# A change to a kernel

A Trainium2 kernel in raw Bass. Each change is traced through the code before it is run; then its result is given, and at the end why.

## The inputs

From the reference program:

~~~python
kernel_name = 'mk_vit_tower_d1_tok_img512_r4_a8257f'
~~~

The reference program's inputs, by name, type and shape:

~~~text
x: float32 [64, 3, 224, 224]
L0_tok_W: float32 [128, 2352]
L0_tok_b: float32 [128]
L0_tok_class_token: float32 [1, 128]
L0_tok_pos_embed: float32 [65, 128]
L0_attn_w_qkv: float32 [384, 128]
L0_attn_w_agg: float32 [128, 128]
L0_attn_b_agg: float32 [128]
L0_ffn_router_w: float32 [128, 4]
L0_ffn_router_b: float32 [4]
L0_ffn_enc_w1: float32 [4, 128, 256]
L0_ffn_enc_b1: float32 [4, 256]
L0_ffn_enc_w2: float32 [4, 256, 256]
L0_ffn_enc_b2: float32 [4, 256]
L0_ffn_enc_g: float32 [4, 256]
L0_ffn_enc_beta: float32 [4, 256]
L0_ffn_attn_in_w: float32 [4, 256, 768]
L0_ffn_attn_in_b: float32 [4, 768]
L0_ffn_attn_out_w: float32 [4, 256, 256]
L0_ffn_attn_out_b: float32 [4, 256]
L0_ffn_lstm_wi_f: float32 [4, 256, 1024]
L0_ffn_lstm_wh_f: float32 [4, 256, 1024]
L0_ffn_lstm_b_f: float32 [4, 1024]
L0_ffn_lstm_wi_b: float32 [4, 256, 1024]
L0_ffn_lstm_wh_b: float32 [4, 256, 1024]
L0_ffn_lstm_b_b: float32 [4, 1024]
L0_ffn_sig_w1: float32 [4, 512, 256]
L0_ffn_sig_b1: float32 [4, 256]
L0_ffn_sig_w2: float32 [4, 256, 256]
L0_ffn_sig_b2: float32 [4, 256]
L0_ffn_tan_w1: float32 [4, 512, 256]
L0_ffn_tan_b1: float32 [4, 256]
L0_ffn_tan_w2: float32 [4, 256, 256]
L0_ffn_tan_b2: float32 [4, 256]
L0_ffn_dec_w1: float32 [4, 256, 256]
L0_ffn_dec_b1: float32 [4, 256]
L0_ffn_dec_w2: float32 [4, 256, 128]
L0_ffn_dec_b2: float32 [4, 128]
L0_ffn_dec_g: float32 [4, 128]
L0_ffn_dec_beta: float32 [4, 128]
~~~

## The kernel

This version passes the check below. Parts that the changes do not touch are left out, as marked.

~~~python
from contextlib import ExitStack
import concourse.bass as bass
from concourse import mybir
F32 = mybir.dt.float32
F16 = mybir.dt.float16
I32 = mybir.dt.int32
ALU = mybir.AluOpType
ACT = mybir.ActivationFunctionType
AX = mybir.AxisListType
ds = bass.ds
P = 128
IMAGES, CHANNELS, GRID, PATCH = 64, 3, 8, 28
ROWS = CHANNELS * PATCH
SIDE = GRID * PATCH
SEQ = GRID * GRID + 1
TOKENS = IMAGES * SEQ
HID = 128
D = 256
KD = D // P
EXPERTS = 4
HEAD = 16
EPS = 1e-5
BASE = 4
SCALE = HEAD ** -0.5
GROUP = 4
UNIT = GROUP * SEQ
WIDE = 416
WSTEPS = TOKENS // WIDE
# ... lines 29 to 35 stand in the diff
assert WSTEPS * WIDE == TOKENS and (WSTEPS - DEPTH) % RING == 0
def semaphores(nc, ctx, tag=""):
    made = []
    def sem(name):
        made.append(ctx.enter_context(nc.semaphore(tag + name)))
        return made[-1]
    return sem, made
def open_block(nc, ctx, made):
# ... lines 44 to 49 left out
    ctx.callback(clear)
# ... lines 51 to 64 left out
def make_identity(pool, tile, zeroed, done):
    pool.memset(tile[:, :], 0.0).then_inc(zeroed, 1)
    pool.wait_ge(zeroed, BASE + 1)
    pool.affine_select(out=tile[:, :], in_=tile[:, :], compare_op=ALU.not_equal, fill=1.0, base=0,
                       pattern=[[-1, P]], channel_multiplier=1).then_inc(done, 1)
def tokens_stage(nc, ps, io, h0, ident):
    XI = 4
# ... lines 72 to 75 left out
    SPLIT = ((0, 32), (32, 64), (64, ROWS))
# ... lines 77 to 79 left out
        sb = lambda name, shape: ctx.enter_context(nc.sbuf_tensor(name, shape, F32))
        sem, made = semaphores(nc, ctx)
# ... lines 82 to 87 left out
        bias = sb("tok_bias", [P, 1])
# ... lines 89 to 91 left out
        consts, w_in = sem("consts_loaded"), sem("w_loaded")
        id_zero, id_done = sem("id_zeroed"), sem("id_done")
        turned, kept, padded = sem("w_turned"), sem("w_kept"), sem("rows_padded")
        packed_act, packed_dve = sem("packed_by_act"), sem("packed_by_dve")
        summed, stored, cls_done = sem("tok_summed"), sem("tok_stored"), sem("cls_done")
# ... lines 97 to 211 left out
        sb = lambda name, shape: ctx.enter_context(nc.sbuf_tensor(tag + name, shape, F32))
        sem, made = semaphores(nc, ctx, tag)
# ... lines 214 to 223 left out
        inverted, normed, spilled = sem("inverted"), sem("normed"), sem("spilled")
# ... lines 225 to 297 left out
class Attention:
    UNITS = IMAGES // GROUP
    HALF = 4
    CLS = 32
    def __init__(self, nc, ctx, make_sem, tag, C, split=False):
        sb = lambda name, shape, dt=F32: ctx.enter_context(nc.sbuf_tensor(tag + name, shape, dt))
        self.split = split
        self.passes = PASSES if split else ((0, 0),)
        sem = lambda name: make_sem(tag + name)
        self.C, self.NH = C, P // HEAD
        self.steps = GROUP * C
        self.TURN = 3 if self.steps > 4 else 2
        self.WEIGH = self.TURN + 1
# ... lines 311 to 314 left out
        self.km = sb("km", [P, 2, self.NH, SEQ])
        self.qc = sb("qc", [P, 2, GROUP, self.CLS])
        self.v = sb("v", [SEQ, 2 * GROUP, C * 4, 4, HEAD])
        self.p = sb("p", [P, 4, self.HALF + 1, SEQ])
        self.pt = sb("pt", [SEQ, GROUP, C, self.NH, SEQ])
        self.o = sb("o", [P, 2, C, UNIT])
        self.mx = sb("mx", [P, 2, self.HALF + 1])
        self.sm = sb("sm", [P, 4, self.HALF + 1])
        self.ri = sb("ri", [P, 4, self.HALF + 1])
# ... lines 324 to 336 left out
        self.after = [self.order[s * per:(s + 1) * per] for s in range(self.steps)]
    def place(self, s):
        return s % self.steps // self.C, s % self.C
    def slots(self, s):
        return self.HALF + (s % self.steps < self.C)
    def run(self, eng, base, unit):
        unit(base, 0, 0, True, False)
        with eng.Fori(0, self.UNITS // 2 - 1) as i:
            for r in range(2):
                unit(base + i * 2 + 1 + r, i * 2 + 1 + r, 1 - r, False, False)
        unit(base + self.UNITS - 1, self.UNITS - 1, 1, False, True)
    def pool_setup(self, pool):
        pool.memset(self.v[:, :, :, :, :], 0.0).then_inc(self.v_zeroed, 1)
        pool.memset(self.mask[:, :], 1.0).then_inc(self.mask_done, 1)
        pool.wait_ge(self.mask_done, BASE + 1)
        pool.affine_select(out=self.mask[:, :], in_=self.mask[:, :], compare_op=ALU.is_ge, fill=0.0, base=0,
                           pattern=[[-HEAD, self.CLS]], channel_multiplier=1).then_inc(self.mask_done, 1)
        pool.wait_ge(self.mask_done, BASE + 2)
        pool.affine_select(out=self.mask[:, :], in_=self.mask[:, :], compare_op=ALU.is_ge, fill=0.0, base=HEAD - 1,
                           pattern=[[HEAD, self.CLS]], channel_multiplier=-1).then_inc(self.mask_done, 1)
        pool.wait_ge(self.mask_done, BASE + 3)
    def pool_run(self, pool, base):
        C, n, NP = self.C, self.steps, self.pieces
        def mask_keys(unit, par, s, start):
            b, c = self.place(s)
            pool.wait_ge(self.piece_kept, BASE + unit * NP + self.index["k", c] + 1)
            pool.wait_ge(self.scored, BASE + unit * n + (0 if start else s - 1))
            if s < C:
                pool.tensor_tensor(
                    self.qc[:, s % 2],
                    self.q[:, par, c, 0:UNIT:SEQ].unsqueeze(2).broadcast_to([P, GROUP, self.CLS]),
                    self.mask[:, :].unsqueeze(1).broadcast_to([P, GROUP, self.CLS]), ALU.mult).then_inc(self.class_masked, 1)
            pool.tensor_tensor(
                self.km[:, s % 2],
                self.k[:, par, c, b * SEQ:(b + 1) * SEQ].unsqueeze(1).broadcast_to([P, self.NH, SEQ]),
                self.mask[:, 0:self.NH].unsqueeze(2).broadcast_to([P, self.NH, SEQ]), ALU.mult).then_inc(self.keys_masked, 1)
        def norm(unit, s):
            pool.wait_ge(self.inverted, BASE + unit * n + s)
            v, k = (s - 1) % 4, self.slots(s - 1)
            pool.tensor_tensor(self.p[:, v, 0:k], self.p[:, v, 0:k],
                               self.ri[:, v, 0:k].unsqueeze(2).broadcast_to([P, k, SEQ]),
                               ALU.mult).then_inc(self.normed, 1)
        def unit_(unit, at, par, first, last):
            for s in range(n):
                if s + 1 < n:
                    mask_keys(unit, par, s + 1, False)
                elif not last:
                    mask_keys(unit + 1, 1 - par, 0, False)
                if s or not first:
                    norm(unit, s)
        mask_keys(base, 0, 0, True)
        self.run(pool, base, unit_)
        norm(base + self.UNITS, 0)
    def pe_piece(self, pe, ps, w_in, unit, par, idx):
        C = self.C
        kind, m = self.order[idx]
        bank = ps[:, 6 + idx % 2, :]
# ... lines 394 to 435 left out
        def unit_(unit, at, par, first, last):
            issued = 0
            for s in range(n):
                b, c = self.place(s)
                g = unit * n + s
                pe.wait_ge(self.piece_kept, BASE + unit * NP + self.index["q", c] + 1)
                pe.wait_ge(self.keys_masked, BASE + g + 1)
                pe.wait_ge(self.shifted, BASE + unit * n + (max(s - 1, 0) if first else s - 1))
                if s < C:
                    pe.wait_ge(self.class_masked, BASE + unit * C + c + 1)
                    for b_ in range(GROUP):
                        pe.matmul(ps[b_ * self.CLS:(b_ + 1) * self.CLS, s % 2, self.HALF * SEQ:(self.HALF + 1) * SEQ],
                                  self.qc[:, s % 2, b_, :], self.k[:, par, c, b_ * SEQ:(b_ + 1) * SEQ],
                                  start=True, stop=True)
                for a in range(2):
                    mm = pe.matmul(ps[64 * a:64 * a + 64, s % 2, 0:self.HALF * SEQ],
                                   self.q[:, par, c, b * SEQ + 1:(b + 1) * SEQ],
                                   self.km[:, s % 2, self.HALF * a:self.HALF * (a + 1), :], start=True, stop=True)
                mm.then_inc(self.scored, 1)
                behind(unit, par, s, first, (unit + 1) * NP + issued)
                for piece in [] if last else self.after[s]:
                    idx = self.index[piece]
                    issued = idx + 1
                    pe.wait_ge(self.x_copied, BASE + unit + 2)
                    pe.wait_ge(self.piece_kept, BASE + (unit + 1) * NP + idx - 1)
                    pe.wait_ge(self.out_kept, BASE + (unit if first or s >= self.WEIGH else unit - 1) * C)
                    self.pe_piece(pe, ps, w_in, unit + 1, 1 - par, idx)
# ... lines 463 to 480 left out
        src = self.p[:, v % 4]
# ... lines 482 to 502 left out
    def dve_run(self, dve, base, ps, src, extra=None):
# ... lines 504 to 520 left out
        def unit_(unit, at, par, first, last):
            for s in range(n):
                g = unit * n + s
                if s == 0 and not last:
                    take(unit + 1, at + 1, 1 - par, unit)
                dve.wait_ge(self.scored, BASE + g + 1)
                outputs = extra is not None and s == self.steps - 2 and not first
                k = self.slots(s)
                scores = ps[:, s % 2, 0:k * SEQ].rearrange("p (h k) -> p h k", k=SEQ)
                dve.tensor_reduce(self.mx[:, s % 2, 0:k], scores, AX.X, ALU.max).then_inc(self.maxed, 1)
                dve.wait_ge(self.maxed, BASE + g + 1)
                dve.wait_ge(self.turned, BASE + unit * n + (max(s - 3, 0) if first else s - 3))
                dve.tensor_tensor(self.p[:, s % 4, 0:k], scores,
                                  self.mx[:, s % 2, 0:k].unsqueeze(2).broadcast_to([P, k, SEQ]),
                                  ALU.subtract).then_inc(self.shifted, 1)
                if outputs:
                    dve.wait_ge(self.out_kept, BASE + unit * self.C)
                if s or not first:
                    sums(unit, s)
                if outputs:
                    extra(at)
# ... lines 542 to 548 left out
    def act_piece(self, act, ps, bias_q, factor, unit, par, idx):
        C = self.C
        kind, m = self.order[idx]
        act.wait_ge(self.piece_done, BASE + unit * self.pieces + idx + 1)
        bank = ps[:, 6 + idx % 2, :]
# ... lines 554 to 565 left out
    def act_run(self, act, base, ps, bias_q, bias_o, store_o, factor=1.0):
# ... lines 567 to 588 left out
        def unit_(unit, at, par, first, last):
            for s in range(n):
                if s >= self.TURN or not first:
                    keep_turned(unit, s)
                act.wait_ge(self.shifted, BASE + unit * n + s + 1)
                k = self.slots(s)
                act.activation(self.p[:, s % 4, 0:k], self.p[:, s % 4, 0:k], ACT.Exp, scale=SCALE).then_inc(self.exped, 1)
                if s >= self.WEIGH or not first:
                    keep_weighed(unit, par, s)
                if 0 <= s - self.TURN < C:
                    keep_class(unit, s)
                if s == self.WEIGH and not first:
                    outputs(unit, at)
                for piece in [] if last else self.after[s]:
                    self.act_piece(act, ps, bias_q, factor, unit + 1, 1 - par, self.index[piece])
        for idx in range(self.pieces):
            self.act_piece(act, ps, bias_q, factor, base, 0, idx)
        self.run(act, base, unit_)
        end = base + self.UNITS
        for s in range(self.WEIGH):
            if s < self.TURN:
# ... lines 610 to 615 stand in the diff
        sem, made = semaphores(nc, ctx)
        att = Attention(nc, ctx, sem, "a1_", 1)
        rows = sb("a1_rows", [P, 4, HID])
        cols = sb("a1_cols", [P, 4, P])
        bias = sb("a1_bias", [P, 1])
        loaded, turned, kept = sem("a1_loaded"), sem("a1_w_turned"), sem("a1_w_kept")
        block = open_block(nc, ctx, made)
        w_in, w_out = cols[:, 0:3, :].rearrange("p a b -> p (a b)").unsqueeze(1).unsqueeze(1), cols[:, 3:4, :]
        @block.sync
        def _(sp):
            sp.dma_start(rows[:, 0:3, :], io["w_qkv"].rearrange("(a p) d -> p a d", p=P)).then_inc(loaded, 16)
            sp.dma_start(rows[:, 3, :], io["w_agg"]).then_inc(loaded, 16)
            sp.dma_start(bias[:, :], io["b_agg"].rearrange("(p a) -> p a", a=1)).then_inc(loaded, 16)
        @block.gpsimd
        def _(pool):
            att.pool_setup(pool)
# ... lines 632 to 646 left out
        def _(act):
            def store(at, m, bank, b):
# ... lines 649 to 654 left out
        sb = lambda name, shape: ctx.enter_context(nc.sbuf_tensor(name, shape, F32))
        ident = sb("ident", [P, P])
# ... lines 657 to 665 left out
def experts_stage(nc, ps, io, z2_dram, x_dram, peak_dram):
    with ExitStack() as ctx:
        sb = lambda name, shape: ctx.enter_context(nc.sbuf_tensor(name, shape, F32))
        sem, made = semaphores(nc, ctx)
        ident = sb("x_ident", [P, P])
        z = sb("x_z", [P, TOKENS])
        h = sb("x_h", [P, KD, TOKENS])
        xo = sb("x_out", [P, SEQ, KD, IMAGES])
# ... lines 674 to 682 left out
        w_in = ctx.enter_context(nc.sbuf_tensor("w_in", [P, KD, 2, 3 * D], F16))
# ... lines 684 to 690 left out
        factor = sb("x_factor", [P, 1])
        w_out = sb("w_out", [P, KD, D])
# ... lines 693 to 696 left out
        in_b = sb("in_b", [P, 3 * KD])
        out_b = sb("out_b", [P, KD])
        mean = sb("x_mean", [P, P])
        eps = sb("x_eps", [P, 1])
        h1 = sb("x_h1", [P, 2, KD, WIDE])
        hc = sb("x_hc", [P, RING, KD, WIDE])
# ... lines 703 to 709 stand in the diff
            sem("x_" + n) for n in ("gained", "measured", "most_turned", "most_shared", "sizing", "w_high", "w_low")]
        SIZING = 6
# ... lines 712 to 717 left out
        squared, varied, rooted, inverted, h_ready = (sem("x_squared"), sem("x_varied"), sem("x_rooted"),
                                                      sem("x_inverted"), sem("x_h_ready"))
        saved = sem("x_saved")
        block = open_block(nc, ctx, made)
# ... lines 722 to 744 left out
        def _(pool):
            make_identity(pool, ident, id_zero, id_done)
            pool.memset(mean[:, :], 1.0 / D).then_inc(ones, 1)
# ... lines 748 to 751 left out
            att.pool_setup(pool)
            with pool.Fori(0, EXPERTS) as e:
                def body(k, slot, live):
                    par = slot % 2
                    if live(2):
                        pool.wait_ge(inverted, BASE + e * STEPS + k - 1)
                        pool.tensor_tensor(h[:, :, ds((k - 2) * WIDE, WIDE)], hc[:, (slot - 2) % RING],
# ... lines 759 to 765 stand in the diff
            pe.wait_ge(id_done, BASE + 1)
            pe.wait_ge(consts, BASE + 16 * len(VECTORS))
            pe.transpose(ps[:, 0, 0:EXPERTS * NVEC], vec_rows[:, :],
                         ident[0:EXPERTS * NVEC, 0:EXPERTS * NVEC]).then_inc(vec_turned, 1)
            pe.wait_ge(z_in, BASE + 16)
            with pe.Fori(0, EXPERTS) as e:
# ... lines 772 to 776 left out
                for m in range(3 * KD):
                    for k in range(KD):
                        mm = pe.matmul(ps[:, 6, m:m + 1], raw_in[:, k, m * P:(m + 1) * P], vec[:, at + k:at + k + 1],
                                       start=(k == 0), stop=(k == KD - 1))
                mm.then_inc(prep_sums, 1)
                pe.wait_ge(prep_step, BASE + e * PREP + 3)
                for m in range(KD):
                    for k in range(KD):
                        mm = pe.matmul(ps[:, 7, m:m + 1], raw_out[:, k, m * P:(m + 1) * P],
# ... lines 786 to 792 left out
                def body(k, slot, live):
                    par = slot % 2
                    at = e * STEPS + k
                    if live(0):
                        pe.wait_ge(h1_kept, BASE + at * KD)
                        for m in range(KD):
                            pe.matmul(ps[:, m, 0:WIDE], w1[:, m * P:(m + 1) * P], z[:, ds(k * WIDE, WIDE)],
                                      start=True, stop=True).then_inc(h1_done, 1)
                    if live(1):
                        pe.wait_ge(h1_kept, BASE + at * KD)
                        pe.wait_ge(h2_kept, BASE + (at - 1) * KD)
                        for m in range(KD):
                            for kk in range(KD):
                                mm = pe.matmul(ps[:, 2 + m, 0:WIDE], w2[:, kk, m * P:(m + 1) * P], h1[:, 1 - par, kk, :],
                                               start=(kk == 0), stop=(kk == KD - 1))
                            mm.then_inc(h2_done, 1)
                    if live(2):
                        pe.wait_ge(squared, BASE + at - 1)
                        pe.wait_ge(rooted, BASE + at - 2)
                        for kk in range(KD):
                            mm = pe.matmul(ps[:, 4, 0:WIDE], mean[:, :], sq[:, par, kk, :],
                                           start=(kk == 0), stop=(kk == KD - 1))
# ... lines 815 to 821 stand in the diff
            for at, k in VECTORS.values():
                dve.tensor_copy(vec_all[:, :, at:at + k],
                                ps[:, 0, EXPERTS * at:EXPERTS * (at + k)].rearrange("p (e k) -> p e k", k=k)).then_inc(vec_kept, 1)
            dve.wait_ge(vec_kept, BASE + len(VECTORS))
            with dve.Fori(0, EXPERTS) as e:
                V = {name: vec[:, at:at + k] for name, (at, k) in VECTORS.items()}
                b = e * PREP
                dve.wait_ge(att.out_kept, BASE + e * att.UNITS * KD)
                dve.wait_ge(raw_loaded, BASE + (e + 1) * 64)
                dve.tensor_copy(vec[:, :], vec_all[:, ds(e, 1), :].rearrange("p a v -> p (a v)")).then_inc(prep_step, 1)
                dve.tensor_reduce(row_sum[:, :], raw_w2[:, :, :], AX.X, ALU.add).then_inc(prep_step, 1)
                dve.wait_ge(prep_sums, BASE + e * 3 + 2)
                dve.wait_ge(prep_step, BASE + b + 2)
                dve.tensor_tensor(in_b[:, :], ps[:, 6, 0:3 * KD], V["in_b"], ALU.add).then_inc(prep_step, 1)
# ... lines 836 to 850 left out
                dve.tensor_tensor(out_b[:, :], ps[:, 7, 0:KD], V["out_b"], ALU.add).then_inc(prep_step, 1)
# ... lines 852 to 866 left out
                def body(k, slot, live):
                    par = slot % 2
                    at = e * STEPS + k
                    if live(1):
                        if live(RING + 1):
                            dve.wait_ge(h_ready, BASE + at - RING)
                        for m in range(KD):
                            dve.wait_ge(h2_done, BASE + (at - 1) * KD + m + 1)
                            dve.tensor_scalar(hc[:, (slot - 1) % RING, m, :], ps[:, 2 + m, 0:WIDE], b2c[:, m:m + 1], None,
                                              ALU.add).then_inc(h2_kept, 1)
                    if live(2):
# ... lines 878 to 880 left out
                        dve.reciprocal(rs[:, par, :], sd[:, par, :]).then_inc(inverted, 1)
                wide_steps(dve, body)
                dve.wait_ge(w_high, BASE + e + 1)
                for k in range(KD):
                    op = dve.scalar_tensor_tensor(out=w_in[:, k, 1, :], in0=raw_in[:, k, :], scalar=w_scale[:, 0:1],
                                                  in1=w_in[:, k, 0, :], op0=ALU.mult, op1=ALU.subtract)
# ... lines 887 to 896 stand in the diff
                              ("in_b", "attn_in_b"), ("out_b", "attn_out_b")):
                at, k = VECTORS[name]
                act.dma_start(vec_rows[EXPERTS * at:EXPERTS * (at + k), :],
                              io[key].rearrange("e (k p) -> (e k) p", p=P)).then_inc(consts, 16)
            with act.Fori(0, EXPERTS) as e:
                act.wait_ge(prepared, BASE + e + 1)
                at = VECTORS["b1"][0]
                def body(k, slot, live):
                    par = slot % 2
                    at_ = e * STEPS + k
                    if live(0):
                        for m in range(KD):
# ... lines 909 to 911 left out
                            act.activation(h1[:, par, m, :], ps[:, m, 0:WIDE], ACT.Relu,
                                           bias=vec[:, at + m:at + m + 1]).then_inc(h1_kept, 1)
# ... lines 914 to 918 left out
                    if live(2):
                        act.wait_ge(varied, BASE + at_ - 1)
                        if live(4):
                            act.wait_ge(inverted, BASE + at_ - 3)
                        act.activation(sd[:, par, :], ps[:, 4, 0:WIDE], ACT.Sqrt, bias=eps[:, 0:1]).then_inc(rooted, 1)
                wide_steps(act, body)
                act.wait_ge(sizing, BASE + (e + 1) * SIZING)
                act.activation(w_in[:, :, 0, :], raw_in[:, :, :], ACT.Identity, scale=w_scale[:, 0:1]).then_inc(w_high, 1)
                act.wait_ge(saved, BASE + e * 16)
# ... lines 928 to 935 stand in the diff
    COLUMNS = ((0, 0, 2 * D), (2 * D, 3 * D, D), (3 * D, 2 * D, D))
    TRIPS = (SEQ - 1) // 2
    GROUPS = EXPERTS * 2
    MATRICES = GROUPS * 2
    STAGES = 4
    UNITS = IMAGES // GROUP
    with ExitStack() as ctx:
        sb = lambda name, shape, dt=F32: ctx.enter_context(nc.sbuf_tensor(name, shape, dt))
        sem, made = semaphores(nc, ctx)
        ident = sb("l_ident", [P, P])
        ones = sb("l_ones", [3, P])
        peak = sb("l_peak", [P, EXPERTS, UNITS])
        w = sb("l_w", [P, EXPERTS, 2, 2 * KD, 2, G4], F16)
        bias = sb("l_bias", [P, EXPERTS, G4])
        x = sb("l_x", [P, 2, EXPERTS, KD, IMAGES])
# ... lines 951 to 966 left out
        scale = sb("l_scale", [P, GROUPS, 2])
# ... lines 968 to 972 left out
        x_in, x_high, x_low = sem("l_x_in"), sem("l_x_high"), sem("l_x_low")
        measured, most_turned, most_shared, sizing, scaled, w_high, w_low = [
            sem("l_" + n) for n in ("measured", "most_turned", "most_shared", "sizing", "scaled", "w_high", "w_low")]
        summed, biased, gated, ig_done, fc_done, cell_done, squashed, h_done, turned, h_high, h_low = [
            sem("l_" + n) for n in ("summed", "biased", "gated", "ig_done", "fc_done", "cell_done", "squashed",
                                    "h_done", "turned", "h_high", "h_low")]
# ... lines 979 to 1240 left out
def head_stage(nc, ps, io, h1_dram, z2_dram, mem_dram, out):
    TC = 5
    W = TC * IMAGES
    CHUNKS = SEQ // TC
    BLOCKS = -(-W // P)
    WT = BLOCKS * P
    with ExitStack() as ctx:
        sb = lambda name, shape, dt=F32: ctx.enter_context(nc.sbuf_tensor(name, shape, dt))
        sem, made = semaphores(nc, ctx)
        ident = sb("h_ident", [P, P])
        h1 = sb("h_h1", [P, TOKENS])
        z2s = sb("h_z2s", [P, SEQ + 1, IMAGES])
        PLACE, at = {}, 0
# ... lines 1254 to 1259 left out
        NW = len(PLACE)
# ... lines 1261 to 1269 left out
        factor = sb("h_factor", [P, EXPERTS, NW])
# ... lines 1271 to 1319 left out
        out_done, vec_turned, vec_kept = sem("h_out_done"), sem("h_vec_turned"), sem("h_vec_kept")
        block = open_block(nc, ctx, made)
        E = EXPERTS
# ... lines 1323 to 1609 left out
                dve.tensor_reduce(squares[:, :, e], sq[:, :, :], AX.X, ALU.add).then_inc(S["summed"], 1)
# ... lines 1611 to 1634 left out
                dve.tensor_tensor(weight[:, :, :], inverse[:, :, :], share[:, :, :], ALU.mult).then_inc(S["weighed"], 1)
# ... lines 1636 to 1749 left out
def vit_tower(nc, inputs, out):
    first = dict(x="x", tok_W="L0_tok_W", tok_b="L0_tok_b", cls="L0_tok_class_token", pos="L0_tok_pos_embed",
                 w_qkv="L0_attn_w_qkv", w_agg="L0_attn_w_agg", b_agg="L0_attn_b_agg")
    experts = {name[len("L0_ffn_"):]: ap for name, ap in inputs.items() if name.startswith("L0_ffn_")}
    scratch = lambda name, *shape: nc.dram_tensor(name, shape, F32).ap()
# ... lines 1755 to 1757 left out
    peak = scratch("peak_scratch", P, EXPERTS * IMAGES // GROUP)
# ... lines 1759 to 1783 left out
    (shape, dtype), = _OUTS
# ... lines 1785 to 1788 left out
~~~

## The check

Each version is built for the chip and then run in the instruction-level simulator with its race detector on. The run must end, and the outputs must be finite and agree with the reference within bounds. A version can fail by a data race, a semaphore race, a deadlock, NaN or inf, wrong values, a read of memory that it has not written, or a refusal by the build. The simulator fills memory that was never written with NaN and refuses most reads of bytes that still belong to an earlier tile.

## Change 1, to the kernel above

~~~diff
--- before.py
+++ after.py
@@ -29,7 +29,7 @@
 PASSES = ((0, 0), (1, 0), (0, 1))
 TOP = 2.0 ** 13
 TINY = 2.0 ** -50
-NORMED = TOP / 16
+NORMED = TOP / 32
 EXPONENT = 0x7F800000
 DEPTH = 2
 RING = 4
@@ -610,6 +610,369 @@
                 keep_turned(end, s)
             keep_weighed(end, 0, s)
         outputs(end, self.UNITS)
+class ImageAttention:
+    UNITS = IMAGES // GROUP
+    KEYS = SEQ - 1
+    PAIRS = 4
+    CLS = 32
+    TURN, WEIGH, KEEP = 3, 4, 5
+    def __init__(self, nc, ctx, make_sem, tag):
+        sb = lambda name, shape, dt=F32: ctx.enter_context(nc.sbuf_tensor(tag + name, shape, dt))
+        K = self.KEYS
+        self.x0 = sb("x0", [P, 2, KD, IMAGES], F16)
+        self.x32 = sb("x32", [P, KD, GROUP, K])
+        self.x = sb("x", [P, 2, 2, KD, GROUP, K], F16)
+        self.q0 = sb("q0", [P, self.UNITS, KD, GROUP])
+        self.v0 = sb("v0", [P, KD, IMAGES])
+        self.q = sb("q", [P, 2, KD, GROUP, K])
+        self.k = sb("k", [P, 2, KD, GROUP, K])
+        self.km = sb("km", [P, 2, KD, 4, K])
+        self.qc = sb("qc", [P, GROUP, KD, 2, self.CLS])
+        self.v = sb("v", [P, 2 * GROUP, KD, self.PAIRS, 2 * HEAD])
+        self.p = sb("p", [P, 4, 2, 5, SEQ])
+        self.pt = sb("pt", [P, 2 * GROUP, self.PAIRS, 2, SEQ])
+        self.o = sb("o", [P, 2, KD, UNIT])
+        self.mx = sb("mx", [P, 2, 2, 5])
+        self.sm = sb("sm", [P, 4, 2, 5])
+        self.ri = sb("ri", [P, 4, 2, 5])
+        self.mask8 = sb("mask8", [P, 8])
+        self.mask4 = sb("mask4", [P, 4])
+        self.mask_c = sb("mask_c", [P, KD, 2, self.CLS])
+        sem = lambda name: make_sem(tag + name)
+        self.zeroed, self.mask_done, self.cleared = sem("zeroed"), sem("mask_done"), sem("cleared")
+        self.x0_high, self.x0_low, self.first_done, self.first_kept = [
+            sem(n) for n in ("x0_high", "x0_low", "first_done", "first_kept")]
+        self.x_moved, self.x_high, self.x_low = [sem(n) for n in ("x_moved", "x_high", "x_low")]
+        self.q_done, self.q_kept, self.k_done, self.k_kept = [sem(n) for n in ("q_done", "q_kept", "k_done", "k_kept")]
+        self.v_done, self.v_kept, self.out_done, self.out_kept = [
+            sem(n) for n in ("v_done", "v_kept", "out_done", "out_kept")]
+        self.keys_masked, self.class_masked, self.scored, self.maxed, self.shifted, self.exped = [
+            sem(n) for n in ("keys_masked", "class_masked", "scored", "maxed", "shifted", "exped")]
+        self.summed, self.inverted, self.normed, self.turned, self.turn_kept = [
+            sem(n) for n in ("summed", "inverted", "normed", "turned", "turn_kept")]
+        self.class_turned, self.class_kept, self.weighed, self.o_kept = [
+            sem(n) for n in ("class_turned", "class_kept", "weighed", "o_kept")]
+    def run(self, eng, e, unit):
+        n, base = self.UNITS, e * self.UNITS
+        for u in range(4):
+            unit(base + u, u, u % 2, u)
+        with eng.Fori(0, (n - 6) // 2) as i:
+            for r in range(2):
+                unit(base + i * 2 + 4 + r, i * 2 + 4 + r, r, None)
+        for u in range(n - 2, n + 3):
+            unit(base + u, u, u % 2, u)
+    def image_in(self, u, s, lag=0):
+        return u is None or 0 <= GROUP * u + s - lag < IMAGES
+    def unit_in(self, u, ahead=0):
+        return u is None or 0 <= u + ahead < self.UNITS
+    def count(self, unit, u, k):
+        return unit * GROUP + (k if u is None else max(k, -GROUP * u))
+    def slots(self, s):
+        return 5 if s % GROUP == 0 else 4
+    def scores(self, ps, s):
+        k = self.slots(s)
+        return ps[:, 2 * (s % 2):2 * (s % 2) + 2, 0:k * SEQ].rearrange("p r (h k) -> p r h k", k=SEQ)
+    def pool_setup(self, pool):
+        pool.memset(self.v[:, :, :, :, :], 0.0).then_inc(self.zeroed, 1)
+        pool.memset(self.mask_c[:, :, :, :], 0.0).then_inc(self.mask_done, 1)
+        pool.memset(self.mask8[:, :], 1.0).then_inc(self.mask_done, 1)
+        pool.wait_ge(self.mask_done, BASE + 2)
+        pool.affine_select(out=self.mask8[:, :], in_=self.mask8[:, :], compare_op=ALU.is_ge, fill=0.0, base=0,
+                           pattern=[[-HEAD, 8]], channel_multiplier=1).then_inc(self.mask_done, 1)
+        pool.wait_ge(self.mask_done, BASE + 3)
+        pool.affine_select(out=self.mask8[:, :], in_=self.mask8[:, :], compare_op=ALU.is_ge, fill=0.0, base=HEAD - 1,
+                           pattern=[[HEAD, 8]], channel_multiplier=-1).then_inc(self.mask_done, 1)
+        pool.wait_ge(self.mask_done, BASE + 4)
+        pool.tensor_tensor(self.mask4[:, :], self.mask8[:, 0:4], self.mask8[:, 4:8], ALU.add).then_inc(self.mask_done, 1)
+        for c in range(KD):
+            for r in range(2):
+                at = 4 * r + (c ^ r)
+                for i in range(2):
+                    pool.tensor_copy(self.mask_c[:, c, i, at:at + 3:2],
+                                     self.mask8[:, 4 * r + i:4 * r + i + 3:2]).then_inc(self.mask_done, 1)
+        pool.wait_ge(self.mask_done, BASE + 13)
+    def pool_run(self, pool, e):
+        base = e * self.UNITS
+        def mask_keys(unit, par, s, scored):
+            pool.wait_ge(self.k_kept, BASE + unit + 1)
+            pool.wait_ge(self.scored, BASE + scored)
+            pool.tensor_tensor(
+                self.km[:, s % 2],
+                self.k[:, par, :, s, :].unsqueeze(2).broadcast_to([P, KD, 4, self.KEYS]),
+                self.mask4[:, :].unsqueeze(1).unsqueeze(3).broadcast_to([P, KD, 4, self.KEYS]),
+                ALU.mult).then_inc(self.keys_masked, 1)
+        def mask_class(at, scored):
+            pool.wait_ge(self.scored, BASE + scored)
+            pool.tensor_tensor(
+                self.qc[:, :, :, :, :].rearrange("p b c i j -> p b c (i j)"),
+                self.q0[:, ds(at, 1)].rearrange("p u c b -> p b (u c)").unsqueeze(3).broadcast_to(
+                    [P, GROUP, KD, 2 * self.CLS]),
+                self.mask_c[:, :, :, :].rearrange("p c i j -> p c (i j)").unsqueeze(1).broadcast_to(
+                    [P, GROUP, KD, 2 * self.CLS]),
+                ALU.mult).then_inc(self.class_masked, 1)
+        def unit_(unit, at, par, u):
+            for s in range(GROUP):
+                if self.image_in(u, s, -1):
+                    if s + 1 < GROUP:
+                        mask_keys(unit, par, s + 1, self.count(unit, u, s))
+                    else:
+                        mask_keys(unit + 1, 1 - par, 0, self.count(unit, u, s))
+                if s == 1 and self.unit_in(u, 1):
+                    mask_class(at + 1, self.count(unit, u, s))
+                if self.image_in(u, s, 1):
+                    v, k = (s - 1) % 4, self.slots(s - 1)
+                    pool.wait_ge(self.inverted, BASE + self.count(unit, u, s))
+                    pool.tensor_tensor(self.p[:, v, :, 0:k], self.p[:, v, :, 0:k],
+                                       self.ri[:, v, :, 0:k].unsqueeze(3).broadcast_to([P, 2, k, SEQ]),
+                                       ALU.mult).then_inc(self.normed, 1)
+        pool.wait_ge(self.first_kept, BASE + 2 * e + 1)
+        mask_class(0, base * GROUP)
+        mask_keys(base, 0, 0, base * GROUP)
+        self.run(pool, e, unit_)
+    def pe_project(self, pe, bank, w_in, at, x):
+        for k in range(KD):
+            for i, (a, b) in enumerate(PASSES):
+                mm = pe.matmul(bank, w_in[:, k, b, at:at + P], x[:, a, k],
+                               start=(k == 0 and i == 0), stop=(k == KD - 1 and i == len(PASSES) - 1))
+        return mm
+    def pe_queries(self, pe, bank, w_in, par):
+        for m in range(KD):
+            mm = self.pe_project(pe, bank[:, m * 256:(m + 1) * 256], w_in, m * P,
+                                 self.x[:, par].rearrange("p a k b t -> p a k (b t)"))
+        mm.then_inc(self.q_done, 1)
+    def pe_keys(self, pe, bank, w_in, par):
+        for m in range(KD):
+            mm = self.pe_project(pe, bank[:, m * 256:(m + 1) * 256], w_in, D + m * P,
+                                 self.x[:, par].rearrange("p a k b t -> p a k (b t)"))
+        mm.then_inc(self.k_done, 1)
+    def pe_values(self, pe, ps, w_in, par, s):
+        w = w_in[:, :, :, 2 * D:3 * D].rearrange("p k a (g i d) -> p k a i g d", i=2, d=HEAD)
+        for k in range(KD):
+            for n, (a, b) in enumerate(PASSES):
+                for i in range(2):
+                    mm = pe.matmul(ps[64 * i:64 * i + 64, 6, 0:P], self.x[:, par, a, k, s, :], w[:, k, b, i],
+                                   start=(k == 0 and n == 0), stop=(k == KD - 1 and n == len(PASSES) - 1))
+        mm.then_inc(self.v_done, 1)
+    def pe_class(self, pe, ps, par):
+        for i in range(2):
+            for c in range(KD):
+                for b in range(GROUP):
+                    pe.matmul(ps[32 * b:32 * b + 32, i, 4 * SEQ + 1:5 * SEQ], self.qc[:, b, c, i, :], self.k[:, par, c, b, :],
+                              start=(c == 0), stop=(c == KD - 1))
+    def pe_out(self, pe, ps, w_out, par, m):
+        for k in range(KD):
+            mm = pe.matmul(ps[:, 7, 0:UNIT], w_out[:, k, m * P:(m + 1) * P], self.o[:, par, k, :],
+                           start=(k == 0), stop=(k == KD - 1))
+        mm.then_inc(self.out_done, 1)
+    def pe_run(self, pe, e, ps, w_in, w_out, ident):
+        base = e * self.UNITS
+        def unit_(unit, at, par, u):
+            for s in range(GROUP):
+                n = lambda k: self.count(unit, u, s + k)
+                if self.image_in(u, s):
+                    pe.wait_ge(self.q_kept, BASE + unit + 1)
+                    pe.wait_ge(self.keys_masked, BASE + n(1))
+                    pe.wait_ge(self.shifted, BASE + n(-1))
+                if u == 0 and s == 0:
+                    pe.wait_ge(self.class_masked, BASE + unit + 1)
+                    pe.wait_ge(self.k_kept, BASE + unit + 1)
+                    self.pe_class(pe, ps, par)
+                if self.image_in(u, s, 1):
+                    pe.wait_ge(self.v_kept, BASE + n(-1))
+                    self.pe_values(pe, ps, w_in, par if s else 1 - par, (s - 1) % GROUP)
+                if self.image_in(u, s):
+                    for r in range(2):
+                        for a in range(2):
+                            mm = pe.matmul(pairs(ps[64 * a:64 * a + 64, 2 * (s % 2) + r, 0:4 * SEQ]),
+                                           self.q[64 * r:64 * r + 64, par, a ^ r, s, :],
+                                           self.km[64 * r:64 * r + 64, s % 2, a ^ r].rearrange("p (g h) k -> p g (h k)", h=2),
+                                           start=True, stop=True)
+                    mm.then_inc(self.scored, 1)
+                if self.image_in(u, s, self.TURN):
+                    v = (s - self.TURN) % 4
+                    pe.wait_ge(self.normed, BASE + n(1 - self.TURN))
+                    pe.wait_ge(self.turn_kept, BASE + n(-self.TURN))
+                    for h in range(self.PAIRS):
+                        mm = pe.transpose(ps[:, 4, h * P:(h + 1) * P],
+                                          pairs(self.p[:, v, h // 2, 0:4].rearrange("p h k -> p (h k)"))[:, h % 2], ident[:, :])
+                    mm.then_inc(self.turned, 1)
+                if self.image_in(u, s, self.WEIGH):
+                    v = (par if s >= self.WEIGH else 1 - par) * GROUP + (s - self.WEIGH) % GROUP
+                    pe.wait_ge(self.turn_kept, BASE + n(1 - self.WEIGH))
+                    pe.wait_ge(self.v_kept, BASE + n(1 - self.WEIGH))
+                    pe.wait_ge(self.o_kept, BASE + n(-self.WEIGH))
+                    if s == 0:
+                        pe.wait_ge(self.class_kept, BASE + unit)
+                    for c in range(KD):
+                        for h in range(self.PAIRS):
+                            mm = pe.matmul(ps[32 * h:32 * h + 32, 5, c * SEQ:(c + 1) * SEQ], self.v[:, v, c, h, :],
+                                           self.pt[:, v, h, c ^ (h // 2), :], start=True, stop=True)
+                    mm.then_inc(self.weighed, 1)
+                if s == 3 and self.unit_in(u):
+                    for i in range(2):
+                        mm = pe.matmul(ps[64 * i:64 * i + 64, 5, 256:256 + P], self.p[:, 0, i, 4, 1:SEQ], ident[:, :],
+                                       start=True, stop=True)
+                    mm.then_inc(self.class_turned, 1)
+                if s == 3 and self.unit_in(u, 1):
+                    pe.wait_ge(self.class_masked, BASE + unit + 2)
+                    pe.wait_ge(self.k_kept, BASE + unit + 2)
+                    pe.wait_ge(self.shifted, BASE + n(0))
+                    self.pe_class(pe, ps, 1 - par)
+                if s == 0 and self.unit_in(u, -2):
+                    pe.wait_ge(self.o_kept, BASE + (unit - 1) * GROUP)
+                    pe.wait_ge(self.out_kept, BASE + (unit - 2) * KD)
+                    self.pe_out(pe, ps, w_out, par, 0)
+                if s == 1 and self.unit_in(u, 1):
+                    if self.unit_in(u, -2):
+                        pe.wait_ge(self.out_kept, BASE + (unit - 2) * KD + 1)
+                    pe.wait_ge(self.x_low, BASE + unit + 2)
+                    self.pe_keys(pe, ps[:, 7, :], w_in, 1 - par)
+                if s == 2 and self.unit_in(u, 1):
+                    pe.wait_ge(self.k_kept, BASE + unit + 2)
+                    self.pe_queries(pe, ps[:, 7, :], w_in, 1 - par)
+                if s == 3 and self.unit_in(u, -2):
+                    if self.unit_in(u, 1):
+                        pe.wait_ge(self.q_kept, BASE + unit + 2)
+                    pe.wait_ge(self.out_kept, BASE + (unit - 2) * KD + 1)
+                    self.pe_out(pe, ps, w_out, par, 1)
+        def pairs(row):
+            return row.rearrange("p (g x) -> p g x", g=2)[:, :, 1:2 * SEQ - 1]
+        pe.wait_ge(self.x0_low, BASE + e + 1)
+        for j, at in enumerate((0, P, 2 * D, 2 * D + P)):
+            mm = self.pe_project(pe, ps[:, 7, j * IMAGES:(j + 1) * IMAGES], w_in, at, self.x0[:, :, :, :])
+        mm.then_inc(self.first_done, 1)
+        pe.wait_ge(self.x_low, BASE + base + 1)
+        self.pe_keys(pe, ps[:, 6, :], w_in, 0)
+        self.pe_queries(pe, ps[:, 5, :], w_in, 0)
+        pe.wait_ge(self.cleared, BASE + 3 * (e + 1))
+        self.run(pe, e, unit_)
+    def dve_move(self, dve, src, unit, at):
+        dve.wait_ge(self.x_low, BASE + unit)
+        now = src[:, :, ds(at * UNIT, UNIT)].rearrange("p c (b t) -> p c b t", t=SEQ)
+        dve.tensor_tensor(self.x32[:, :, :, :], now[:, :, :, 1:SEQ],
+                          now[:, :, :, 0:1].broadcast_to([P, KD, GROUP, self.KEYS]), ALU.subtract).then_inc(self.x_moved, 1)
+    def dve_split(self, dve, unit, par, done):
+        dve.wait_ge(self.x_moved, BASE + unit + 1)
+        dve.wait_ge(self.v_done, BASE + done)
+        dve.tensor_scalar(self.x[:, par, 0], self.x32[:, :, :, :], NORMED, None, ALU.mult).then_inc(self.x_high, 1)
+        dve.wait_ge(self.x_high, BASE + unit + 1)
+        dve.scalar_tensor_tensor(out=self.x[:, par, 1], in0=self.x32[:, :, :, :], scalar=NORMED, in1=self.x[:, par, 0],
+                                 op0=ALU.mult, op1=ALU.subtract).then_inc(self.x_low, 1)
+    def dve_queries(self, dve, bank, factor, unit, at, par):
+        dve.wait_ge(self.q_done, BASE + unit + 1)
+        dve.scalar_tensor_tensor(
+            out=self.q[:, par].rearrange("p c b t -> p (c b) t"), in0=bank.rearrange("p (g t) -> p g t", t=self.KEYS),
+            scalar=factor, in1=self.q0[:, ds(at, 1)].rearrange("p u c b -> p (u c b)").unsqueeze(2).broadcast_to(
+                [P, KD * GROUP, self.KEYS]),
+            op0=ALU.mult, op1=ALU.add).then_inc(self.q_kept, 1)
+    def dve_run(self, dve, e, ps, src, factor, largest):
+        base = e * self.UNITS
+        def unit_(unit, at, par, u):
+            for s in range(GROUP):
+                n = lambda k: self.count(unit, u, s + k)
+                if self.image_in(u, s, self.KEEP):
+                    b = (s - self.KEEP) % GROUP
+                    opar = par if s == 0 else 1 - par
+                    back = at * GROUP + (s - self.KEEP)
+                    dve.wait_ge(self.weighed, BASE + n(1 - self.KEEP))
+                    if s == 0 and self.unit_in(u, -1):
+                        dve.wait_ge(self.class_kept, BASE + unit)
+                    if s == 1 and self.unit_in(u, -3):
+                        dve.wait_ge(self.out_done, BASE + (unit - 2) * KD)
+                    dve.tensor_tensor(self.o[:, opar, :, b * SEQ:(b + 1) * SEQ],
+                                      ps[:, 5, 0:KD * SEQ].rearrange("p (c q) -> p c q", c=KD),
+                                      self.v0[:, :, ds(back, 1)].broadcast_to([P, KD, SEQ]),
+                                      ALU.add).then_inc(self.o_kept, 1)
+                if s == 3 and self.unit_in(u, 1):
+                    self.dve_queries(dve, ps[:, 7, :], factor, unit + 1, at + 1, 1 - par)
+                if self.image_in(u, s):
+                    k, v, now = self.slots(s), s % 4, self.scores(ps, s)
+                    dve.wait_ge(self.scored, BASE + n(1))
+                    dve.tensor_reduce(self.mx[:, s % 2, :, 0:k], now, AX.X, ALU.max).then_inc(self.maxed, 1)
+                    dve.wait_ge(self.maxed, BASE + n(1))
+                    dve.wait_ge(self.turned, BASE + n(-3))
+                    if s == 0:
+                        dve.wait_ge(self.class_turned, BASE + unit)
+                    dve.tensor_tensor(self.p[:, v, :, 0:k], now,
+                                      self.mx[:, s % 2, :, 0:k].unsqueeze(3).broadcast_to([P, 2, k, SEQ]),
+                                      ALU.subtract).then_inc(self.shifted, 1)
+                if self.image_in(u, s, 1):
+                    k, v = self.slots(s - 1), (s - 1) % 4
+                    dve.wait_ge(self.exped, BASE + n(0))
+                    dve.tensor_reduce(self.sm[:, v, :, 0:k], self.p[:, v, :, 0:k], AX.X, ALU.add).then_inc(self.summed, 1)
+                    dve.wait_ge(self.summed, BASE + n(0))
+                    dve.reciprocal(self.ri[:, v, :, 0:k], self.sm[:, v, :, 0:k]).then_inc(self.inverted, 1)
+                if s == 0 and self.unit_in(u, 1):
+                    self.dve_split(dve, unit + 1, 1 - par, self.count(unit, u, 0))
+                if s == 1 and self.unit_in(u, -3):
+                    dve.wait_ge(self.out_kept, BASE + (unit - 2) * KD)
+                    largest(at - 3)
+                if s == 2 and self.unit_in(u, 2):
+                    self.dve_move(dve, src, unit + 2, at + 2)
+        dve.wait_ge(self.out_kept, BASE + base * KD)
+        for lo, hi in ((0, 1), (2 * SEQ - 1, 2 * SEQ + 1), (4 * SEQ - 1, 4 * SEQ + 1)):
+            dve.memset(ps[:, 0:4, lo:hi], 0.0).then_inc(self.cleared, 1)
+        first = src[:, :, :].rearrange("p c (b t) -> p c b t", t=SEQ)[:, :, :, 0]
+        dve.tensor_scalar(self.x0[:, 0], first, NORMED, None, ALU.mult).then_inc(self.x0_high, 1)
+        dve.wait_ge(self.x0_high, BASE + e + 1)
+        dve.scalar_tensor_tensor(out=self.x0[:, 1], in0=first, scalar=NORMED, in1=self.x0[:, 0],
+                                 op0=ALU.mult, op1=ALU.subtract).then_inc(self.x0_low, 1)
+        self.dve_move(dve, src, base, 0)
+        self.dve_split(dve, base, 0, base * GROUP)
+        self.dve_move(dve, src, base + 1, 1)
+        dve.wait_ge(self.first_kept, BASE + 2 * e + 2)
+        self.dve_queries(dve, ps[:, 5, :], factor, base, 0, 0)
+        self.run(dve, e, unit_)
+    def act_keys(self, act, bank, factor, unit, par):
+        act.wait_ge(self.k_done, BASE + unit + 1)
+        act.activation(self.k[:, par], bank.rearrange("p (c b t) -> p c b t", c=KD, b=GROUP),
+                       ACT.Identity, scale=factor).then_inc(self.k_kept, 1)
+    def act_run(self, act, e, ps, bias_q, bias_o, store_o, factor):
+        base = e * self.UNITS
+        def keep_out(unit, at, m):
+            act.wait_ge(self.out_done, BASE + unit * KD + m + 1)
+            store_o(at, m, ps[:, 7, 0:UNIT], bias_o[:, m:m + 1]).then_inc(self.out_kept, 1)
+        def unit_(unit, at, par, u):
+            for s in range(GROUP):
+                n = lambda k: self.count(unit, u, s + k)
+                if s == 0 and self.unit_in(u, -3):
+                    keep_out(unit - 3, at - 3, 1)
+                if s == 1 and self.unit_in(u, -2):
+                    keep_out(unit - 2, at - 2, 0)
+                if s == 2 and self.unit_in(u, 1):
+                    self.act_keys(act, ps[:, 7, :], factor, unit + 1, 1 - par)
+                if self.image_in(u, s, 1):
+                    v = (par if s >= 1 else 1 - par) * GROUP + (s - 1) % GROUP
+                    act.wait_ge(self.v_done, BASE + n(0))
+                    for i in range(2):
+                        op = act.activation(
+                            self.v[64 * i:64 * i + 64, v, :, :, HEAD * i:HEAD * (i + 1)].rearrange("p c h d -> p (c h) d"),
+                            ps[64 * i:64 * i + 64, 6, 0:P].rearrange("p (g d) -> p g d", d=HEAD),
+                            ACT.Identity, scale=factor[64 * i:64 * i + 64])
+                    op.then_inc(self.v_kept, 1)
+                if self.image_in(u, s, self.TURN):
+                    v = (par if s >= self.TURN else 1 - par) * GROUP + (s - self.TURN) % GROUP
+                    act.wait_ge(self.turned, BASE + n(1 - self.TURN))
+                    act.copy(self.pt[:, v, :, :, 1:SEQ].rearrange("p h a q -> p (h a) q"),
+                             ps[:, 4, :].rearrange("p (g q) -> p g q", q=self.KEYS)).then_inc(self.turn_kept, 1)
+                if s == 3 and self.unit_in(u):
+                    act.wait_ge(self.class_turned, BASE + unit + 1)
+                    act.copy(self.pt[:, par * GROUP:(par + 1) * GROUP, :, :, 0].rearrange("p b h a -> p b (h a)"),
+                             ps[:, 5, 256:256 + P].rearrange("p (b j) -> p b j", b=GROUP)[:, :, 0:8]).then_inc(self.class_kept, 1)
+                if self.image_in(u, s):
+                    k = self.slots(s)
+                    act.wait_ge(self.shifted, BASE + n(1))
+                    act.activation(self.p[:, s % 4, :, 0:k], self.p[:, s % 4, :, 0:k], ACT.Exp,
+                                   scale=SCALE).then_inc(self.exped, 1)
+        act.wait_ge(self.first_done, BASE + e + 1)
+        for c in range(KD):
+            op = act.activation(self.q0[:, :, c, :], ps[:, 7, c * IMAGES:(c + 1) * IMAGES].rearrange("p (u b) -> p u b", b=GROUP), ACT.Identity,
+                                bias=bias_q[:, c:c + 1], scale=factor)
+        op.then_inc(self.first_kept, 1)
+        act.activation(self.v0[:, :, :].rearrange("p c b -> p (c b)"), ps[:, 7, 2 * IMAGES:4 * IMAGES], ACT.Identity,
+                       scale=factor).then_inc(self.first_kept, 1)
+        self.act_keys(act, ps[:, 6, :], factor, base, 0)
+        self.run(act, e, unit_)
 def first_attention_stage(nc, ps, io, z, out, ident):
     with ExitStack() as ctx:
         sb = lambda name, shape: ctx.enter_context(nc.sbuf_tensor(name, shape, F32))
@@ -703,7 +1066,7 @@
         sq = sb("x_sq", [P, 2, KD, WIDE])
         sd = sb("x_sd", [P, 2, WIDE])
         rs = sb("x_rs", [P, 2, WIDE])
-        att = Attention(nc, ctx, sem, "ax_", KD, split=True)
+        att = ImageAttention(nc, ctx, sem, "ax_")
         peak = sb("x_peak", [P, EXPERTS * att.UNITS])
         peaked = sem("x_peaked")
         gained, measured, most_turned, most_shared, sizing, w_high, w_low = [
@@ -759,7 +1122,7 @@
                                            rs[:, par, :].unsqueeze(1).broadcast_to([P, KD, WIDE]),
                                            ALU.mult).then_inc(h_ready, 1)
                 wide_steps(pool, body)
-                att.pool_run(pool, e * att.UNITS)
+                att.pool_run(pool, e)
         @block.tensor
         def _(pe):
             pe.wait_ge(ones, BASE + 3)
@@ -815,7 +1178,7 @@
                         mm.then_inc(varied, 1)
                 wide_steps(pe, body)
                 pe.wait_ge(w_low, BASE + e + 1)
-                att.pe_run(pe, e * att.UNITS, ps, w_in, w_out, ident)
+                att.pe_run(pe, e, ps, w_in, w_out, ident)
         @block.vector
         def _(dve):
             dve.wait_ge(vec_turned, BASE + 1)
@@ -887,10 +1250,10 @@
                 op.then_inc(w_low, 1)
                 dve.wait_ge(h_ready, BASE + (e + 1) * STEPS)
                 def largest(at):
-                    dve.tensor_reduce(peak[:, ds(e * att.UNITS + at - 1, 1)],
-                                      xo[:, :, :, ds((at - 1) * GROUP, GROUP)].rearrange("p t k b -> p (t k) b"),
+                    dve.tensor_reduce(peak[:, ds(e * att.UNITS + at, 1)],
+                                      xo[:, :, :, ds(at * GROUP, GROUP)].rearrange("p t k b -> p (t k) b"),
                                       AX.XY, ALU.max, apply_absolute_value=True).then_inc(peaked, 1)
-                att.dve_run(dve, e * att.UNITS, ps, h, largest)
+                att.dve_run(dve, e, ps, h, factor[:, 0:1], largest)
         @block.scalar
         def _(act):
             for name, key in (("b1", "enc_b1"), ("b2", "enc_b2"), ("g", "enc_g"), ("beta", "enc_beta"),
@@ -928,8 +1291,8 @@
                 def store(at, m, bank, b):
                     dst = xo[:, :, m, ds(at * GROUP, GROUP)].rearrange("p t b -> p b t")
                     return act.activation(dst, bank.rearrange("p (b t) -> p b t", t=SEQ), ACT.Identity, bias=b)
-                act.wait_ge(att.v_zeroed, BASE + 1)
-                att.act_run(act, e * att.UNITS, ps, in_b, out_b, store, factor[:, 0:1])
+                act.wait_ge(att.zeroed, BASE + 1)
+                att.act_run(act, e, ps, in_b, out_b, store, factor[:, 0:1])
 def lstm_stage(nc, ps, io, x_dram, peak_dram, mem_dram):
     HALF = IMAGES
     G4 = 4 * D
~~~

### Trace

**Step 1. Hunks.**
- `NORMED`: TOP/16 becomes TOP/32, a scale on the fp16 split of x.
- `class ImageAttention`: new SBUF buffers, masks and semaphores. PSUM: banks 0–3 scores, 4 transposes, 5 weighed sums plus class turn, 6 values, 7 projections.
- `att = ImageAttention(...)`: replaces `Attention(..., split=True)`.
- Pool and PE calls: pass `e` instead of `e * att.UNITS`.
- `largest`: index `at` instead of `at - 1`; `dve_run` also gets `factor`.
- ACT: waits on `zeroed`, calls `act_run` with `e`.

**Step 2. Are all 16 units run with the right parity?** UNITS = 64/4 = 16. `run` does u = 0..3, then Fori over 5 pairs (units 4..13, par = r), then 14..18. With u None every `image_in` and `unit_in` guard is true; the largest ahead is 13+2 = 15 and the deepest lag 3 units or 5 images. `largest(at - 3)` runs for u = 3..18, so at 0..15: 16 `peaked` increments. Moves 2+14, splits 1+15, queries 1+15, class masks 1+15 all give 16.

**Step 3. Score layout.** `pairs` takes columns 1..128 and 131..258 of 260. Slots of 65 then have their class key at 0, 129, 130, 259 and (slot 4) 260. The memsets cover (0,1), (129,131), (259,261): exactly those. `pe_class` writes 261..324 of banks 0 and 1 on all four 32-row blocks, so slot 4 has no unwritten column. It is read only at s = 0, which uses those banks. DVE clears banks 0–3 after `h_ready` reaches (e+1)*STEPS, so the wide steps there are over; PE waits `cleared` 3*(e+1) before any score.

**Step 4. Does a start flag lose a partial sum?** `pe_class` loops i, c, b: bank i, quadrant b gets c=0 with start, then c=1 without, and no other start in that quadrant between. The later score matmul clears bits over the bank, not data, which is what the Trainium skill's PSUM page states. Values run k, n, i with i on separate quadrants. Projection halves finish before the next half starts. All hold.

**Step 5. Head indices.** Row block a of bank r uses channel half a^r, rows 64r. Transpose h takes r = h//2, pair h%2; ACT stores `pt[v,h,a,1+q]`; weighing reads `c ^ (h // 2)`, hence a = c^r. Output rows 32h match channels 64r+32(h%2). Class column j = 2h+a: `mask_c` sets at = 4r+(c^r) and at+2 from heads 4r+i and 4r+i+2, which is head 2h+i. The class turn lands on partitions 64i+key and copies j into `(h a)`. They agree. `mask_done` counts 1+1+1+1+1+8 = 13, the final wait.

**Step 6. Arithmetic.** Keys use x−x0, so the class key scores 0 and the others shift by a constant, leaving softmax unchanged. q = factor·bank + q0 restores the full query. Values use differences plus `v0`; the class value is zero, so `pt` need not hold it. TOP/32 = 256 leaves fp16 room for a doubled difference. The lines setting `factor` are left out; whether they name `NORMED` is unseen.

**Step 7. Bank 7.** Unit u: s=0 PE out m=0; ACT keeps it at s=1. s=1 PE keys wait `out_kept` (unit-2)*2+1; ACT keeps at s=2. s=2 queries wait `k_kept` unit+2; DVE keeps at s=3. s=3 out m=1 waits `q_kept` unit+2; ACT keeps at the next s=0, and the next out waits `out_kept` for it. At u=0 the keys follow PE's `q_kept`, behind which DVE waited `first_kept` 2e+2. Each use is ordered.

**Step 8. Bank 5: does the class turn at s=3 collide with DVE reading the sums just weighed?** PE weighs image 4u−1 and at once writes 256..383 of the same bank. DVE reads that image at the next unit's s=0, behind `class_kept` ≥ BASE+unit, hence after the turn and after ACT's read. DVE's previous read is before the weigh by `o_kept` n(-4). PE's next weigh at s=0 waits `class_kept` too. The first queries in bank 5 are read before `q_kept`, which PE awaits. No collision.

**Step 9. Banks 0–3, 4, 6.** Scores s wait `shifted` n(-1), so image s−2 is consumed. The early `pe_class` at s=3 waits `shifted` n(0) = 4·unit+3, so image 2 has left banks 0 and 1. Bank 4 is guarded by `turn_kept` n(-3), bank 6 by `v_kept` n(-1); the first keys in bank 6 precede `keys_masked`. Row tiles r=0 and r=64 write different banks, as the skill's tiling rule requires.

**Step 10. SBUF reuse.** `p[s%4]` waits `turned` n(-3), and at s=0 `class_turned` unit for slot 4. `km` waits `scored` through s−1. `qc` is rewritten after image 0 of the unit is scored, behind its `pe_class`. `x[1-par]` waits `v_done` unit*4, the last values of unit−1. `x32` waits `x_low`. `o` at s=1 waits `out_done` (unit-2)*2, the buffer's reader unit−3. `pt` and `v` are eight deep; PE order before `turned` and `v_done` covers the old reads. `pt` column 0 is awaited by `class_kept`. Zeroes of `v` precede ACT's `zeroed` wait.

**Step 11. Deadlock?** Middle unit: PE s=0 needs `shifted` 4u−1 and `o_kept` 4u−4. DVE's s=0 keep needs `weighed` 4u−4 and `class_kept` u, both from the previous s=3. DVE's split needs `v_done` 4u, issued before the score it already awaited. PE s=1 needs `x_low` from DVE s=0; ACT s=2 keys need PE s=1; PE s=2 queries need ACT s=2, whose preceding exp needs score 1, issued before the keys. DVE s=3 queries need PE s=2. No cycle. At the tail, u=16 and 17 are guarded by `image_in`; u=18 only keeps the last output.

**Step 12. Prologue and expert change.** `x0_low`, `first_done` count once, `first_kept` twice per expert. ACT's q0 and v0 writes follow `first_done`, behind DVE's end of the last expert. Clamped counts give base*4. `out_kept` stays 32 per expert, as the prep wait expects.

**Step 13. Legality and space.** Pool touches SBUF only. Each DVE operation has at most one PSUM input and at most three free dimensions after the rearranges. Score outputs have 256 columns; transposes fill 512. New buffers total about 62 KB, near what the old class held; growth is small.

**Step 14. Weighing.** No fault found. The riskiest access is the class turn into bank 5 beside the weighed sums, closed by `dve.wait_ge(self.class_kept, BASE + unit)` and PE's own wait at s=0. The remaining doubt is left-out lines (`factor`, the savers). The forecast is a pass.

Verdict before the run: it passes the check (chance of passing: 83 in 100).

### Result

The version passed the check. It also gave the right result on a Trainium2 chip.

## Why change 1 passed

A near version deadlocked:

~~~text
DeadlockException: Deadlock detected!
simulate(): machine quiescent with 7 timeline(s) still parked — deadlock:
  Core 0: DVE waits for ACT, ACT waits for PE, PE waits for DVE.
  The program has branches, so an instruction said to be still to come may never run.
  Core 0: DVE is stuck at I-6466 (TensorTensor, kernel.py:882): ax_class_kept (Sem192) is 20 and must be >= 21. ACT I-6757 (TensorCopy, kernel.py:960) adds 1 on each pass of its loop, and ACT is stuck in that loop at I-7279; 7 more instructions would add to it.
[cut]
~~~

From that version to this one:

~~~diff
--- before.py
+++ after.py
@@ -876,5 +876,5 @@
                     back = at * GROUP + (s - self.KEEP)
                     dve.wait_ge(self.weighed, BASE + n(1 - self.KEEP))
-                    if s == 0:
+                    if s == 0 and self.unit_in(u, -1):
                         dve.wait_ge(self.class_kept, BASE + unit)
                     if s == 1 and self.unit_in(u, -3):
~~~

The easiest place to break is the drain after the last real unit. ACT adds to `class_kept` under `if s == 3 and self.unit_in(u):`, so once for u = 0 to 15: 16 times per expert.

DVE's wait `BASE + unit` sits inside `if self.image_in(u, s, self.KEEP):`. At s = 0 that test is 0 <= 4u - 5 < 64, true for u = 2 to 17. At u = 17 the image kept is 63, the last one, so the block does run. An unguarded wait would then ask for BASE + 17 when the first expert supplies only BASE + 16.

The near version's message shows those numbers: `ax_class_kept` "is 20 and must be >= 21", with BASE = 4. DVE parks there, and the message closes the ring: DVE on ACT, ACT on PE, PE on DVE. Its further adding instructions lie behind that ring.

`if s == 0 and self.unit_in(u, -1):` limits the wait to u = 2 to 16, so the highest target is BASE + 16. Dropping it at u = 17 is safe, because no class turn runs at u = 16, and in that expert PE writes bank 5 no more after it weighs image 63, which DVE awaits through `weighed`. PE's like wait stands under `self.image_in(u, s, self.WEIGH)`, which ends at u = 16.

The rule, that a wait must not exceed the increments which can precede it, comes from the code and the message.

The trace in hindsight. Step 8 decided the bank 5 order and holds, but the drain was closed for a wrong reason.

Step 11 is false in "u=16 and 17 are guarded by `image_in`": 4*17 - 5 = 63 passes that test, and `self.unit_in(u, -1)` is what skips the wait. It is also false in "u=18 only keeps the last output": DVE runs `largest(15)` there too, as step 2 counted.

Step 14 quotes the wait as the closing line without its guard. Step 6 on `factor` and step 13's comparison with the old class rested on left-out lines; the result settles that values and space suffice, and the chip's right result settles the values there.

To carry over. When a software pipeline is drained past its last unit, compare each wait's target in the drain trips with the total that its producer's own guard allows, since a consumer's lag guard can stay true one trip longer.
